# A change to a kernel

A Trainium2 kernel in raw Bass. Each change is traced through the code before it is run; then its result is given, and at the end why.

## The inputs

The reference program's inputs, by name, type and shape:

~~~text
r_ids: int32 [2048, 26]
L0_rec_emb: float32 [125000, 64]
L0_rec_cross_w: float32 [3, 1664]
L0_rec_cross_b: float32 [3, 1664]
L0_rec_w1: float32 [1664, 1024]
L0_rec_b1: float32 [1024]
L0_rec_w2: float32 [1024, 512]
L0_rec_b2: float32 [512]
L0_rec_w3: float32 [512, 256]
L0_rec_b3: float32 [256]
L0_rec_out_w: float32 [1920, 1]
L0_rec_out_b: float32 []
~~~

## The kernel

This version passes the check below.

~~~python
import concourse.bass as bass
from concourse import mybir
from contextlib import ExitStack
def dcn_ranker_kernel(nc, r_ids, emb, cross_w, cross_b, w1, b1, w2, b2, w3, b3, out_w, out_b, out):
    F32 = mybir.dt.float32
    F32R = mybir.dt.float32r
    I32 = mybir.dt.int32
    U8 = mybir.dt.uint8
    ALU = mybir.AluOpType
    ACT = mybir.ActivationFunctionType
    P = 128
    B, F = r_ids.shape
    H, E = emb.shape
    D = F * E
    N1, N2, N3 = w1.shape[1], w2.shape[1], w3.shape[1]
    CROSS = cross_w.shape[0]
    TILES = B // P
    K1, K2, K3 = D // P, N1 // P, N2 // P
    VECS = CROSS + 1
    W1C = N1 + VECS
    FPK = P // E
    SIZES = [4, 3, 4, 2]
    NG = len(SIZES)
    GROUPS = [list(range(sum(SIZES[:g]), sum(SIZES[:g + 1]))) for g in range(NG)]
    assert sum(SIZES) == K1
    LAST_GROUPS = [[0, 1, 2, 3], [4, 5, 6], [7, 8], [12], [9, 10], [11]]
    assert sorted(sum(LAST_GROUPS, [])) == list(range(K1))
    def groups(t):
        return LAST_GROUPS if t == TILES - 1 else GROUPS
    FIRST = GROUPS[0][-1] * FPK + FPK
    QUICK = 2
    LOW_BITS = 2 ** (H.bit_length() - 1) - 1
    SP_TILES = list(range(2, TILES - 1))
    SP_REGS = 32
    SP_FIELD = GROUPS[2][-1] * FPK + 1
    SP_BUFS = 4
    ACT_TILES = [2, 3, 4, 5, 6, 8, 9, 10, 11, 12, 13, 14, 15]
    ACT_FIELD = GROUPS[2][-1] * FPK
    ACT_BUFS = 2
    ACT_FIRST = 16
    ACT_REGS = 32
    ONE_RUNS = [(SP_FIELD, range(2, TILES - 1)), (ACT_FIELD, range(2, 7)), (ACT_FIELD, range(8, 16))]
    AT_ROWS = [(f, t) for f, tiles in ONE_RUNS for t in tiles]
    assert sorted(AT_ROWS) == sorted([(SP_FIELD, t) for t in SP_TILES] + [(ACT_FIELD, t) for t in ACT_TILES])
    ROW = E * 4
    BEYOND = 2 * H * ROW
    emb_bytes = bass.AP(emb.bitcast(U8).tensor, 0, [[BEYOND, 1], [1, BEYOND]])
    def of_pool(t, f):
        return not (t in SP_TILES and f == SP_FIELD or t in ACT_TILES and f == ACT_FIELD)
    def fields(ks):
        return range(ks[0] * FPK, (ks[-1] + 1) * FPK)
    cut = -(-W1C // 3)
    cut += cut % 2
    PIECES = [(0, cut), (cut, W1C - (W1C - cut) // 2), (W1C - (W1C - cut) // 2, W1C)]
    assert all((b - a) % 2 == 0 and 256 <= b - a <= 512 for a, b in PIECES)
    HB = N1 // P // 2
    assert N1 % P == 0 and N2 == 4 * P and N3 <= 512 and NG % 2 == 0 and HB * P <= 512
    PACED = K1 - 1 + K2 - 1
    NOT_PACED = [5, 9, 12]
    BEHIND = [18, 16, 15, 14, 13, 11, 9, 7, 7, 6, 3, 0, -1]
    SLACK = {1: 2}
    assert len(BEHIND) == K1 and BEHIND[0] < PACED
    WIDTH = N1
    W2K, W3K = WIDTH // N2, WIDTH // N3
    LOADS = [("w1", k, 1) for k in range(K1)]
    LOADS += [("w2", k, W2K) for k in range(0, K2, W2K)]
    LOADS += [("w3", k, W3K) for k in range(0, K3, W3K)]
    HI_AHEAD = [range(0, 6), range(6, 12), range(12, 16), range(16, len(LOADS))]
    COPIES = 5
    COPY_WITH = 7
    LO_WHOLE = [4, 9, 12, 16]
    LO_READ = [5, 10, 13, 17]
    assert all(HI_AHEAD[g].stop > max(COPIES - 1, GROUPS[g][0] - 1 + COPY_WITH - 1) for g in range(NG))
    ctx = ExitStack()
    with ctx:
        def sb(name, shape, dt=F32):
            return ctx.enter_context(nc.sbuf_tensor(name, shape, dt))
        def pb(name):
            return ctx.enter_context(nc.psum_tensor(name, [P, 512], F32))
        def sem(name):
            return ctx.enter_context(nc.semaphore(name))
        with nc.sbuf_tensor("w1_raw", [P, K1, W1C], F32) as w1_raw, nc.sbuf_tensor("w2_raw", [P, K2, N2], F32) as w2_raw, \
                nc.sbuf_tensor("w3_raw", [P, K3, N3], F32) as w3_raw:
            pass
        w1_lo, w2_lo, w3_lo = sb("w1_lo", [P, K1, W1C], F32R), sb("w2_lo", [P, K2, N2], F32R), sb("w3_lo", [P, K3, N3], F32R)
        w1_hi, w2_hi, w3_hi = sb("w1_hi", [P, K1, W1C], F32R), sb("w2_hi", [P, K2, N2], F32R), sb("w3_hi", [P, K3, N3], F32R)
        h1, h2, h3 = sb("h1", [P, N1]), sb("h2", [P, N2]), sb("h3", [P, N3])
        b1_rows, b2_rows, b3_rows = sb("b1_rows", [P, N1]), sb("b2_rows", [P, N2]), sb("b3_rows", [P, N3])
        out_w_rows = sb("out_w_rows", [P, N3])
        out_b_rows = sb("out_b_rows", [P, 1])
        x_buf = [sb(f"x_raw{b}", [P, D]) for b in range(2)]
        xT_hi, xT_lo = sb("xT_hi", [P, K1, P], F32R), sb("xT_lo", [P, K1, P], F32R)
        h1T_hi, h1T_lo = sb("h1T_hi", [P, K2, P], F32R), sb("h1T_lo", [P, K2, P], F32R)
        h2T_hi, h2T_lo = sb("h2T_hi", [P, K3, P], F32R), sb("h2T_lo", [P, K3, P], F32R)
        end_row = sb("end_row", [P, E])
        past = sb("past", [P, TILES * F], I32)
        ids = sb("ids", [P, TILES * F], I32)
        idx = sb("idx", [P, TILES * F], I32)
        assert 2 * TILES * F <= N1
        clamped, wrap = b1_rows[:, 0:TILES * F], b1_rows[:, TILES * F:2 * TILES * F]
        ONE_BY_ONE = len(SP_TILES) + len(ACT_TILES)
        assert (SP_BUFS + ACT_BUFS) * E + ONE_BY_ONE <= TILES * F
        sp_rows = [ids[:, i * E:(i + 1) * E].bitcast(F32) for i in range(SP_BUFS)]
        act_rows = [ids[:, (SP_BUFS + j) * E:(SP_BUFS + j + 1) * E].bitcast(F32) for j in range(ACT_BUFS)]
        sp_cols = ids[:, (SP_BUFS + ACT_BUFS) * E:(SP_BUFS + ACT_BUFS) * E + ONE_BY_ONE].bitcast(F32)
        at_bytes = sb("at_bytes", [ONE_BY_ONE, P], I32)
        VR = (2 * CROSS + 1) * K1
        vec_rows = sb("vec_rows", [VR, P])
        vec_cols = sb("vec_cols", [P, VR])
        identity = sb("identity", [P, P])
        identity_r = sb("identity_r", [P, P], F32R)
        ones = sb("ones", [P, P])
        bias_sums = sb("bias_sums", [P, CROSS, K1])
        products = sb("products", [P, K1])
        sums, partials = sb("sums", [P, CROSS]), sb("partials", [P, CROSS])
        consts = sb("consts", [P, CROSS])
        dots = sb("dots", [P, TILES, VECS])
        h3_dots = sb("h3_dots", [P, TILES])
        scale = sb("scale", [P, TILES])
        term = sb("term", [P, TILES])
        logits = sb("logits", [P, TILES])
        result = sb("result", [P, TILES])
        table = sb("table", [P, 1])
        l1_bank = [pb(f"l1_bank{i}") for i in range(3)]
        l2_bank = pb("l2_bank")
        x_bank = [pb(f"x_bank{i}") for i in range(2)]
        assert all(len(ks) * P <= 512 - E for t in (0, TILES - 1) for ks in groups(t)[1::2])
        end_bank = x_bank[1][:, 512 - E:512]
        h_bank = [pb(f"h_bank{i}") for i in range(2)]
        l3_bank = [x_bank[0]] * (TILES - 1) + [h_bank[1]]
        H1_LAST = [h_bank[0], x_bank[0], h_bank[1], x_bank[1]]
        QB = K2 // len(H1_LAST)
        NH = N2 // 2
        L2_LAST, H2_PARTS = [l2_bank, l1_bank[0]], [range(0, K3 // 2)] + [range(k, k + 1) for k in range(K3 // 2, K3)]
        H2_LAST = [h_bank[0], x_bank[0], x_bank[1]]
        assert len(H2_PARTS) == len(H2_LAST)
        HI_BANK = [l2_bank, h_bank[1], h_bank[0]]
        HALF = WIDTH // 2
        def parts(n):
            name, k, m = LOADS[n]
            of = {"w1": (w1_raw, w1_hi, w1_lo), "w2": (w2_raw, w2_hi, w2_lo), "w3": (w3_raw, w3_hi, w3_lo)}[name]
            return [w[:, k:k + m, 0:WIDTH // m] for w in of]
        def half_of(part, i):
            m = part.shape[1]
            return part[:, :, i * HALF:(i + 1) * HALF] if m == 1 else part[:, i * m // 2:(i + 1) * m // 2, :]
        def like(bank, part):
            return bank[:, 0:HALF].rearrange("p (m c) -> p m c", m=part.shape[1])
        def bank_of(n, i):
            place = 2 * n + i
            return HI_BANK[place % len(HI_BANK)], max(place - len(HI_BANK) + 1, 0)
        def splits_done(n):
            return 2 * (n + 1)
        ids_loaded = sem("ids_loaded")
        end_row_loaded = sem("end_row_loaded")
        vecs_loaded = sem("vecs_loaded")
        rows_loaded = sem("rows_loaded")
        weights_loaded = [sem(f"weights_loaded{n}") for n in range(len(LOADS))]
        hi_staged = sem("hi_staged")
        hi_split = sem("hi_split")
        weights_split = sem("weights_split")
        identity_set = sem("identity_set")
        ones_set = sem("ones_set")
        identity_r_set = sem("identity_r_set")
        vecs_transposed = sem("vecs_transposed")
        vec_cols_ready = sem("vec_cols_ready")
        cross_hi_ready = sem("cross_hi_ready")
        cross_ready = sem("cross_ready")
        partials_ready = sem("partials_ready")
        consts_summed = sem("consts_summed")
        consts_ready = sem("consts_ready")
        gathered = [[sem(f"gathered{b}_{g}") for g in range(NG)] for b in range(2)]
        gathered_last = [sem(f"gathered_last{g}") for g in range(len(LAST_GROUPS))]
        idx_ready = sem("idx_ready")
        x_whole = sem("x_whole")
        x_transposed = sem("x_transposed")
        sp_cols_ready = sem("sp_cols_ready")
        sp_cols_transposed = sem("sp_cols_transposed")
        sp_idx_ready = sem("sp_idx_ready")
        sp_landed = [sem(f"sp_landed{i}") for i in range(SP_BUFS)]
        sp_placed = sem("sp_placed")
        act_landed = [sem(f"act_landed{j}") for j in range(ACT_BUFS)]
        act_placed = sem("act_placed")
        xT_hi_ready = sem("xT_hi_ready")
        xT_ready = sem("xT_ready")
        chunk_done = sem("chunk_done")
        l1_done = sem("l1_done")
        h1_ready = sem("h1_ready")
        dots_ready = sem("dots_ready")
        h1_transposed = sem("h1_transposed")
        h1T_hi_ready = sem("h1T_hi_ready")
        h1T_ready = sem("h1T_ready")
        l2_done = sem("l2_done")
        h2_ready = sem("h2_ready")
        h2_transposed = sem("h2_transposed")
        h2T_hi_ready = sem("h2T_hi_ready")
        h2T_ready = sem("h2T_ready")
        l3_done = sem("l3_done")
        h3_ready = sem("h3_ready")
        h3_read = sem("h3_read")
        chained = sem("chained")
        logits_ready = sem("logits_ready")
        result_ready = sem("result_ready")
        stored = sem("stored")
        block = ctx.enter_context(nc.Block())
        @block.sync
        def _(sync):
            sync.dma_start(ids[:, :], r_ids.rearrange("(p t) f -> p (t f)", p=P)).then_inc(ids_loaded, 16)
            for n, (name, k, m) in enumerate(LOADS):
                src = {"w1": w1, "w2": w2, "w3": w3}[name][k * P:(k + m) * P, :].rearrange("(m p) c -> p m c", m=m)
                sync.dma_start(parts(n)[0], src).then_inc(weights_loaded[n], 16)
            sync.wait_ge(sp_idx_ready, 1)
            for i, t in enumerate(SP_TILES):
                if i >= SP_BUFS:
                    sync.wait_ge(sp_placed, i - SP_BUFS + 1)
                for p in range(0, P, SP_REGS):
                    regs = [sync.alloc_register(f"sp_row{i}_{p + j}") for j in range(SP_REGS)]
                    row = AT_ROWS.index((SP_FIELD, t))
                    sync.load(regs, at_bytes[row:row + 1, p:p + SP_REGS])
                    for j, reg in enumerate(regs):
                        at = sync.snap(reg, donate=True, min_val=0, max_val=(2 * H - 1) * ROW)
                        sync.dma_start(sp_rows[i % SP_BUFS][p + j:p + j + 1, :].bitcast(U8),
                                       emb_bytes[:, bass.DynSlice(at, ROW)], bounds_check="skip_entire_dma").then_inc(sp_landed[i % SP_BUFS], 16)
            sync.wait_ge(result_ready, 2)
            sync.dma_start(out[:, 0].rearrange("(p t) -> p t", p=P), result[:, :]).then_inc(stored, 16)
            sync.wait_ge(stored, 16)
        @block.gpsimd
        def _(pool):
            pool.memset(identity[:, :], 0.0).then_inc(identity_set, 1)
            pool.wait_ge(identity_set, 1)
            pool.affine_select(out=identity[:, :], in_=identity[:, :], compare_op=ALU.not_equal, fill=1.0,
                               base=0, pattern=[[-1, P]], channel_multiplier=1).then_inc(identity_set, 1)
            pool.memset(ones[:, :], 1.0).then_inc(ones_set, 1)
            def other_engines_turn(t, f):
                if f == 2 and t > 2:
                    pool.wait_ge(h2_transposed, t - 1)
                if f == 4:
                    pool.wait_ge(x_transposed, NG * (t - 1) + 3)
                if f == 14:
                    pool.wait_ge(l1_done, len(PIECES) * (t - 1) + 1)
                if f == 16:
                    pool.wait_ge(h1_transposed, 2 * t)
                    pool.wait_ge(l3_done, t - 1)
                    pool.wait_ge(x_transposed, NG * t + 1)
                if f == 22:
                    pool.wait_ge(l2_done, t)
            for t in range(TILES):
                for g, ks in enumerate(groups(t)):
                    if t == 0:
                        pool.wait_ge(idx_ready, 1 if g == 0 else 3)
                    if t >= 2:
                        read = next(i for i, old in enumerate(GROUPS) if ks[-1] in old)
                        pool.wait_ge(x_transposed, NG * (t - 2) + read + 1)
                    landed = gathered_last[g] if t == TILES - 1 else gathered[t % 2][g]
                    for f in fields(ks):
                        if t == 0 and f == QUICK:
                            pool.wait_ge(idx_ready, 2)
                        if t == 0 and f == GROUPS[-1][0] * FPK:
                            pool.wait_ge(x_transposed, 1)
                        if t > 0 and f % FPK == 0 and f // FPK not in NOT_PACED:
                            pool.wait_ge(chunk_done, max(1, PACED * t - BEHIND[f // FPK] - SLACK.get(t, 0)))
                        if t > 1:
                            other_engines_turn(t, f)
                        if not of_pool(t, f):
                            continue
                        dst = x_buf[t % 2][:, f * E:(f + 1) * E]
                        rows = bass.IndirectOffsetOnAxis(ap=idx[:, t * F + f:t * F + f + 1], axis=0)
                        pool.indirect_dma_start(out=dst, out_offset=None, in_=emb, in_offset=rows).then_inc(landed, 16)
        @block.scalar
        def _(act):
            act.dma_start(vec_rows[0:CROSS * K1, :], cross_w.rearrange("v (k p) -> (v k) p", p=P)).then_inc(vecs_loaded, 16)
            act.dma_start(vec_rows[CROSS * K1:VECS * K1, :],
                          out_w[0:D, 0].rearrange("(k p) -> k p", p=P)).then_inc(vecs_loaded, 16)
            act.dma_start(vec_rows[VECS * K1:VR, :], cross_b.rearrange("v (k p) -> (v k) p", p=P)).then_inc(vecs_loaded, 16)
            act.dma_start(end_row[:, :], emb[H - 1:H, :].broadcast_to([P, E])).then_inc(end_row_loaded, 16)
            act.wait_ge(ones_set, 1)
            act.activation(table[:, :], ones[:, 0:1], ACT.Sigmoid)
            act.wait_ge(identity_set, 2)
            act.activation(identity_r[:, :], identity[:, :], ACT.Copy).then_inc(identity_r_set, 1)
            def split_hi(n):
                raw, hi, _ = parts(n)
                act.wait_ge(weights_loaded[n], 16)
                act.activation(hi, raw, ACT.Copy).then_inc(hi_split, 1)
            def load_rows():
                act.wait_ge(idx_ready, 3)
                for rows, vec in ((b1_rows, b1), (b2_rows, b2), (b3_rows, b3), (out_w_rows, out_w[D:D + N3, 0]), (out_b_rows, out_b)):
                    act.dma_start(rows[:, :], vec.rearrange("(o n) -> o n", o=1).broadcast_to([P, rows.shape[1]])).then_inc(rows_loaded, 16)
            fetched = [0]
            def fetch(share):
                while share > 0 and fetched[0] < P * len(ACT_TILES):
                    j, p = fetched[0] // P, fetched[0] % P
                    if p == 0 and j >= ACT_BUFS:
                        act.wait_ge(act_placed, j - ACT_BUFS + 1)
                    row, rows = AT_ROWS.index((ACT_FIELD, ACT_TILES[j])), min(share, P - p)
                    regs = [act.alloc_register(f"act_row{j}_{p + i}") for i in range(rows)]
                    act.load(regs, at_bytes[row:row + 1, p:p + rows])
                    for i, reg in enumerate(regs):
                        at = act.snap(reg, donate=True, min_val=0, max_val=(2 * H - 1) * ROW)
                        act.dma_start(act_rows[j % ACT_BUFS][p + i:p + i + 1, :].bitcast(U8),
                                      emb_bytes[:, bass.DynSlice(at, ROW)], bounds_check="skip_entire_dma").then_inc(act_landed[j % ACT_BUFS], 16)
                    fetched[0] += rows
                    share -= rows
            def x_hi(t, g):
                act.wait_ge(x_transposed, NG * t + g + 1)
                ks = groups(t)[g]
                act.activation(xT_hi[:, ks[0]:ks[-1] + 1, :].rearrange("p k b -> p (k b)"),
                               x_bank[g % 2][:, 0:len(ks) * P], ACT.Copy).then_inc(xT_hi_ready, 1)
            def h2_hi_last(t):
                for i, (ks, bank) in enumerate(zip(H2_PARTS, H2_LAST)):
                    act.wait_ge(h2_transposed, t + i + 1)
                    act.activation(h2T_hi[:, ks[0]:ks[-1] + 1, :].rearrange("p k b -> p (k b)"),
                                   bank[:, 0:len(ks) * P], ACT.Relu).then_inc(h2T_hi_ready, 1)
            def h1_hi_last(t):
                for q, bank in enumerate(H1_LAST):
                    act.wait_ge(h1_transposed, 2 * t + q + 1)
                    act.activation(h1T_hi[:, q * QB:(q + 1) * QB, :].rearrange("p k b -> p (k b)"),
                                   bank[:, 0:QB * P], ACT.Relu).then_inc(h1T_hi_ready, 1)
            def first_step():
                for g in range(NG):
                    for n in HI_AHEAD[g]:
                        split_hi(n)
                        if n == 0:
                            cross_hi()
                    if g == 1:
                        load_rows()
                    if g == NG - 1:
                        act.wait_ge(sp_idx_ready, 1)
                        fetch(ACT_FIRST)
                    x_hi(0, g)
                fetch(ACT_REGS - ACT_FIRST)
                while fetched[0] < P * len(ACT_TILES):
                    fetch(ACT_REGS)
            def last_step(t):
                for g in range(2, len(LAST_GROUPS)):
                    x_hi(t, g)
                h1_hi_last(t)
                h2_hi_last(t)
            def cross_hi():
                act.wait_ge(vecs_transposed, 1)
                act.activation(vec_cols[:, :], h_bank[0][:, 0:VR], ACT.Copy).then_inc(vec_cols_ready, 1)
                act.wait_ge(vec_cols_ready, 1)
                act.activation(w1_hi[:, :, N1:W1C], vec_cols[:, 0:VECS * K1].rearrange("p (v k) -> p k v", v=VECS),
                               ACT.Copy).then_inc(cross_hi_ready, 1)
            first_step()
            last_step(TILES - 1)
            act.wait_ge(logits_ready, 1)
            act.activation(result[:, 0:TILES - 1], logits[:, 0:TILES - 1], ACT.Sigmoid).then_inc(result_ready, 1)
            act.wait_ge(h3_read, TILES)
            act.activation(result[:, TILES - 1:TILES], h3_dots[:, TILES - 1:TILES], ACT.Sigmoid,
                           bias=term[:, TILES - 1:TILES]).then_inc(result_ready, 1)
        @block.vector
        def _(dve):
            links = [0]
            def link(instruction):
                links[0] += 1
                instruction.then_inc(chained, 1)
                dve.wait_ge(chained, links[0])
            def split_lo(n):
                raw, _, lo = parts(n)
                for i in range(2):
                    dve.wait_ge(hi_staged, 2 * n + i + 1)
                    half = half_of(raw, i)
                    dve.tensor_tensor(half_of(lo, i), half, like(bank_of(n, i)[0], half),
                                      ALU.subtract).then_inc(weights_split, 1)
            def place(t, g):
                if t in SP_TILES and SP_FIELD // FPK in groups(t)[g]:
                    i = SP_TILES.index(t)
                    dve.wait_ge(sp_landed[i % SP_BUFS], 16 * P * (i // SP_BUFS + 1))
                    dve.tensor_copy(x_buf[t % 2][:, SP_FIELD * E:(SP_FIELD + 1) * E], sp_rows[i % SP_BUFS]).then_inc(sp_placed, 1)
                if t in ACT_TILES and ACT_FIELD // FPK in groups(t)[g]:
                    j = ACT_TILES.index(t)
                    dve.wait_ge(act_landed[j % ACT_BUFS], 16 * P * (j // ACT_BUFS + 1))
                    dve.tensor_copy(x_buf[t % 2][:, ACT_FIELD * E:(ACT_FIELD + 1) * E], act_rows[j % ACT_BUFS]).then_inc(act_placed, 1)
            def make_whole(t, g):
                place(t, g)
                ks = groups(t)[g]
                a, n = ks[0] * FPK, len(ks) * FPK
                if t == TILES - 1:
                    if any(of_pool(t, f) for f in range(a, a + n)):
                        dve.wait_ge(gathered_last[g], 16 * sum(of_pool(t, f) for f in range(a, a + n)))
                else:
                    dve.wait_ge(gathered[t % 2][g], 16 * sum(of_pool(u, f) for u in range(t % 2, t + 1, 2) for f in range(a, a + n)))
                if t in SP_TILES and SP_FIELD in range(a, a + n):
                    dve.wait_ge(sp_placed, SP_TILES.index(t) + 1)
                if t in ACT_TILES and ACT_FIELD in range(a, a + n):
                    dve.wait_ge(act_placed, ACT_TILES.index(t) + 1)
                dve.copy_predicated(x_buf[t % 2][:, a * E:(a + n) * E].rearrange("p (f e) -> p f e", e=E),
                                    past[:, t * F + a:t * F + a + n].rearrange("p (f o) -> p f o", o=1).broadcast_to([P, n, E]),
                                    end_bank.rearrange("p (o e) -> p o e", o=1).broadcast_to([P, n, E])).then_inc(x_whole, 1)
            def x_hi(t, g):
                dve.wait_ge(x_transposed, NG * t + g + 1)
                ks = groups(t)[g]
                dve.tensor_copy(xT_hi[:, ks[0]:ks[-1] + 1, :].rearrange("p k b -> p (k b)"),
                                x_bank[g % 2][:, 0:len(ks) * P]).then_inc(xT_hi_ready, 1)
            def relu_hi(bank, cols, hi, done):
                dve.tensor_scalar(hi, bank[:, 0:cols], 0.0, None, ALU.max).then_inc(done, 1)
            def h1_hi(t, half):
                dve.wait_ge(h1_transposed, 2 * t + half + 1)
                relu_hi(h_bank[half], HB * P, h1T_hi[:, half * HB:(half + 1) * HB, :].rearrange("p k b -> p (k b)"), h1T_hi_ready)
            def h2_hi(t):
                dve.wait_ge(h2_transposed, t + 1)
                relu_hi(h_bank[0], K3 * P, h2T_hi[:, :, :].rearrange("p k b -> p (k b)"), h2T_hi_ready)
            def x_lo(t, g):
                dve.wait_ge(xT_hi_ready, NG * t + g + 1)
                ks = groups(t)[g]
                dve.tensor_tensor(xT_lo[:, ks[0]:ks[-1] + 1, :].rearrange("p k b -> p (k b)"), x_bank[g % 2][:, 0:len(ks) * P],
                                  xT_hi[:, ks[0]:ks[-1] + 1, :].rearrange("p k b -> p (k b)").bitcast(F32),
                                  ALU.subtract).then_inc(xT_ready, 1)
            def relu_lo(bank, cols, hi, lo, done):
                dve.scalar_tensor_tensor(out=lo, in0=bank[:, 0:cols], scalar=0.0, in1=hi.bitcast(F32),
                                         op0=ALU.max, op1=ALU.subtract).then_inc(done, 1)
            def l1_out(t):
                for i, ((a, b), bank) in enumerate(zip(PIECES, l1_bank)):
                    e = min(b, N1)
                    dve.wait_ge(l1_done, len(PIECES) * t + i + 1)
                    dve.tensor_tensor(h1[:, a:e], bank[:, 0:e - a], b1_rows[:, a:e], ALU.add).then_inc(h1_ready, 1)
            def dots_out(t):
                a = PIECES[-1][0]
                dve.tensor_copy(dots[:, t, :],
                                l1_bank[-1][:, N1 - a:W1C - a]).then_inc(dots_ready, 1)
            def l2_out(t):
                dve.wait_ge(l2_done, t + 1)
                dve.tensor_tensor(h2[:, :], l2_bank[:, 0:N2], b2_rows[:, :], ALU.add).then_inc(h2_ready, 1)
            def l2_out_last(t, i):
                ks = H2_PARTS[i]
                bank, first = (L2_LAST[0], 0) if i == 0 else (L2_LAST[1], NH)
                dve.wait_ge(l2_done, t + (1 if i == 0 else 2))
                a, b = ks[0] * P, (ks[-1] + 1) * P
                dve.tensor_tensor(h2[:, a:b], bank[:, a - first:b - first], b2_rows[:, a:b], ALU.add).then_inc(h2_ready, 1)
            def h2_lo_last(t, i):
                ks, bank = H2_PARTS[i], H2_LAST[i]
                dve.wait_ge(h2T_hi_ready, t + i + 1)
                part = slice(ks[0], ks[-1] + 1)
                relu_lo(bank, len(ks) * P, h2T_hi[:, part, :].rearrange("p k b -> p (k b)"),
                        h2T_lo[:, part, :].rearrange("p k b -> p (k b)"), h2T_ready)
            def l3_out(t):
                dve.wait_ge(l3_done, t + 1)
                dve.tensor_tensor(h3[:, :], l3_bank[t][:, 0:N3], b3_rows[:, :], ALU.add).then_inc(h3_ready, 1)
                dve.wait_ge(h3_ready, t + 1)
                dve.scalar_tensor_tensor(out=h3[:, :], in0=h3[:, :], scalar=0.0, in1=out_w_rows[:, :], op0=ALU.max,
                                         op1=ALU.mult, accum_out=h3_dots[:, t:t + 1]).then_inc(h3_read, 1)
            def h1_lo(t):
                for half in range(2):
                    h1_hi(t, half)
                    dve.wait_ge(h1T_hi_ready, 2 * t + half + 1)
                    part = slice(half * HB, (half + 1) * HB)
                    relu_lo(h_bank[half], HB * P, h1T_hi[:, part, :].rearrange("p k b -> p (k b)"),
                            h1T_lo[:, part, :].rearrange("p k b -> p (k b)"), h1T_ready)
            def h1_lo_last(t):
                for q, bank in enumerate(H1_LAST):
                    dve.wait_ge(h1T_hi_ready, 2 * t + q + 1)
                    part = slice(q * QB, (q + 1) * QB)
                    relu_lo(bank, QB * P, h1T_hi[:, part, :].rearrange("p k b -> p (k b)"),
                            h1T_lo[:, part, :].rearrange("p k b -> p (k b)"), h1T_ready)
            def h2_lo(t):
                dve.wait_ge(h2T_hi_ready, t + 1)
                relu_lo(h_bank[0], K3 * P, h2T_hi[:, :, :].rearrange("p k b -> p (k b)"),
                        h2T_lo[:, :, :].rearrange("p k b -> p (k b)"), h2T_ready)
            def cross_consts():
                b = vec_cols[:, VECS * K1:VR].rearrange("p (v k) -> p v k", v=CROSS)
                link(dve.tensor_copy(bias_sums[:, 0, :], b[:, 0, :]))
                for i in range(1, CROSS):
                    link(dve.tensor_tensor(bias_sums[:, i, :], bias_sums[:, i - 1, :], b[:, i, :], ALU.add))
                for i in range(CROSS):
                    link(dve.tensor_tensor_reduce(out=products[:, :], in0=bias_sums[:, i, :],
                                                  in1=vec_cols[:, (i + 1) * K1:(i + 2) * K1], scale=1.0, scalar=0.0,
                                                  op0=ALU.mult, op1=ALU.add, accum_out=sums[:, i:i + 1]))
                dve.tensor_copy(partials[:, :], sums[:, :]).then_inc(partials_ready, 1)
            def cross_logits():
                dve.wait_ge(consts_ready, 1)
                dve.wait_ge(dots_ready, TILES)
                link(dve.tensor_scalar(scale[:, :], dots[:, :, 0], 1.0, None, ALU.add))
                for i in range(1, CROSS):
                    link(dve.tensor_tensor(term[:, :], scale[:, :], dots[:, :, i], ALU.mult))
                    link(dve.scalar_tensor_tensor(out=scale[:, :], in0=term[:, :], scalar=consts[:, i - 1:i],
                                                  in1=scale[:, :], op0=ALU.add, op1=ALU.add))
                link(dve.tensor_tensor(scale[:, :], scale[:, :], dots[:, :, CROSS], ALU.mult))
                link(dve.tensor_scalar(term[:, :], scale[:, :], consts[:, CROSS - 1:CROSS], out_b_rows[:, 0:1], ALU.add, ALU.add))
                dve.wait_ge(h3_read, TILES - 1)
                dve.tensor_tensor(logits[:, 0:TILES - 1], term[:, 0:TILES - 1], h3_dots[:, 0:TILES - 1],
                                  ALU.add).then_inc(logits_ready, 1)
            def first_step():
                split = 0
                for g in range(NG):
                    for n in range(split, LO_WHOLE[g]):
                        split_lo(n)
                        if n == 0:
                            dve.wait_ge(end_row_loaded, 16)
                            link(dve.tensor_copy(end_bank, end_row[:, :]))
                    make_whole(0, g)
                    for n in range(LO_WHOLE[g], LO_READ[g]):
                        split_lo(n)
                    x_lo(0, g)
                    split = LO_READ[g]
                    if g == 0:
                        cross_consts()
                for n in range(split, len(LOADS)):
                    split_lo(n)
                dve.wait_ge(consts_summed, 1)
                dve.tensor_copy(consts[:, :], h_bank[1][:, 0:CROSS]).then_inc(consts_ready, 1)
                dve.wait_ge(rows_loaded, 5 * 16)
                l1_out(0)
                dots_out(0)
                h1_lo(0)
            def step(t):
                make_whole(t, 0)
                x_hi(t, 0)
                x_lo(t, 0)
                l2_out(t - 1)
                make_whole(t, 1)
                x_hi(t, 1)
                x_lo(t, 1)
                h2_hi(t - 1)
                h2_lo(t - 1)
                for g in range(2, NG):
                    make_whole(t, g)
                    x_hi(t, g)
                    x_lo(t, g)
                l1_out(t)
                dots_out(t)
                h1_lo(t)
                l3_out(t - 1)
            def last_step(t):
                make_whole(t, 0)
                x_hi(t, 0)
                x_lo(t, 0)
                l2_out(t - 1)
                h2_hi(t - 1)
                h2_lo(t - 1)
                make_whole(t, 1)
                x_hi(t, 1)
                x_lo(t, 1)
                l3_out(t - 1)
                for g in range(2, len(LAST_GROUPS)):
                    make_whole(t, g)
                    x_lo(t, g)
                l1_out(t)
                h1_lo_last(t)
                dots_out(t)
                cross_logits()
                l2_out_last(t, 0)
                h2_lo_last(t, 0)
                l2_out_last(t, 1)
                l2_out_last(t, 2)
                h2_lo_last(t, 1)
                h2_lo_last(t, 2)
                l3_out(t)
            def to_indices(a, b):
                c, w = clamped[:, a:b], wrap[:, a:b]
                link(dve.tensor_scalar(c, ids[:, a:b], float(-H), float(H - 1), ALU.max, ALU.min))
                link(dve.tensor_scalar(w, c, 0.0, float(H), ALU.is_lt, ALU.mult))
                link(dve.tensor_tensor(idx[:, a:b], c, w, ALU.add))
                if a >= QUICK:
                    link(dve.tensor_scalar(past[:, a:b], ids[:, a:b], float(H), None, ALU.is_ge))
                    link(dve.tensor_scalar(ids[:, a:b], ids[:, a:b], LOW_BITS, None, ALU.bitwise_and))
                    link(dve.copy_predicated(idx[:, a:b], past[:, a:b], ids[:, a:b]))
                dve.sem_inc(idx_ready, 1)
            dve.wait_ge(ids_loaded, 16)
            to_indices(0, QUICK)
            to_indices(QUICK, FIRST)
            to_indices(FIRST, TILES * F)
            link(dve.tensor_scalar(past[:, 0:QUICK], ids[:, 0:QUICK], float(H), None, ALU.is_ge))
            dve.wait_ge(idx_ready, 3)
            copied = 0
            for field, tiles in ONE_RUNS:
                a, b, every = tiles[0] * F + field, tiles[-1] * F + field, tiles.step
                dve.scalar_tensor_tensor(out=sp_cols[:, copied:copied + len(tiles)], in0=past[:, a:b + 1:every * F], scalar=float(H),
                                         in1=idx[:, a:b + 1:every * F], op0=ALU.mult, op1=ALU.add).then_inc(sp_cols_ready, 1)
                copied += len(tiles)
            dve.wait_ge(cross_hi_ready, 1)
            dve.tensor_tensor(w1_lo[:, :, N1:W1C], vec_cols[:, 0:VECS * K1].rearrange("p (v k) -> p k v", v=VECS),
                              w1_hi[:, :, N1:W1C].bitcast(F32), ALU.subtract).then_inc(cross_ready, 1)
            dve.wait_ge(sp_cols_transposed, 1)
            dve.tensor_scalar(at_bytes[:, :], x_bank[1][0:ONE_BY_ONE, 0:P], float(ROW), None, ALU.mult).then_inc(sp_idx_ready, 1)
            first_step()
            for t in range(1, TILES - 1):
                step(t)
            last_step(TILES - 1)
        @block.tensor
        def _(pe):
            def three_passes(bank_of, hi, lo, w_hi, w_lo, k, last_k):
                for n, (x, w) in enumerate(((hi, w_hi), (hi, w_lo), (lo, w_hi))):
                    for bank, a, b in bank_of:
                        done = pe.matmul(bank[:, 0:b - a], x[:, k, :], w[:, k, a:b],
                                         start=(k == 0 and n == 0), stop=(k == last_k and n == 2))
                return done
            def transpose_x(t, g):
                if NG * t + g >= 2:
                    pe.wait_ge(xT_ready, NG * t + g - 1)
                ks = groups(t)[g]
                pe.wait_ge(x_whole, NG * t + g + 1)
                if g == 0 and t > 1:
                    pe.wait_ge(h3_ready, t - 1)
                for i, k in enumerate(ks):
                    done = pe.transpose(x_bank[g % 2][:, i * P:(i + 1) * P], x_buf[t % 2][:, k * P:(k + 1) * P], identity[:, :])
                done.then_inc(x_transposed, 1)
            def copy_hi(n):
                if n >= len(LOADS):
                    return
                pe.wait_ge(hi_split, n + 1)
                for i in range(2):
                    bank, free_at = bank_of(n, i)
                    if free_at > 0:
                        pe.wait_ge(weights_split, free_at)
                    half = half_of(parts(n)[1], i)
                    pe.matmul(bank[:, 0:HALF], identity_r[:, :], half.rearrange("p m c -> p (m c)"),
                              start=True, stop=True).then_inc(hi_staged, 1)
            def l1(t, g, part=slice(None), first=False):
                ks, last = groups(t)[g][part], groups(t)[-1][-1]
                if not ks:
                    return
                if ks[0] == 0 and t > 0:
                    pe.wait_ge(dots_ready, t)
                pe.wait_ge(xT_ready, NG * t + g + 1)
                for k in ks:
                    if first:
                        pe.wait_ge(weights_split, splits_done(k))
                        pe.wait_ge(hi_split, k + 1)
                    if k != last:
                        three_passes([(l1_bank[i], a, b) for i, (a, b) in enumerate(PIECES)],
                                     xT_hi, xT_lo, w1_hi, w1_lo, k, last).then_inc(chunk_done, 1)
                    else:
                        for i, (a, b) in enumerate(PIECES):
                            three_passes([(l1_bank[i], a, b)], xT_hi, xT_lo, w1_hi, w1_lo, k, last).then_inc(l1_done, 1)
                    if first:
                        copy_hi(k + COPY_WITH)
            def h1_chunks(t, bank, ks):
                for i, k in enumerate(ks):
                    piece = next(n for n, (a, b) in enumerate(PIECES) if (k + 1) * P <= b)
                    pe.wait_ge(h1_ready, len(PIECES) * t + piece + 1)
                    done = pe.transpose(bank[:, i * P:(i + 1) * P], h1[:, k * P:(k + 1) * P], identity[:, :])
                done.then_inc(h1_transposed, 1)
            def transpose_h1(t):
                if t > 0:
                    pe.wait_ge(h2T_ready, t)
                for half in range(2):
                    h1_chunks(t, h_bank[half], range(half * HB, (half + 1) * HB))
            def transpose_h1_last(t):
                pe.wait_ge(h3_ready, t)
                for q, bank in enumerate(H1_LAST):
                    h1_chunks(t, bank, range(q * QB, (q + 1) * QB))
            def l2(t, ks):
                pe.wait_ge(h1T_ready, 2 * t + 1 + ks[-1] // HB)
                if t == 0:
                    last = LOADS.index(("w2", ks[-1] // W2K * W2K, W2K))
                    pe.wait_ge(weights_split, splits_done(last))
                    pe.wait_ge(hi_split, last + 1)
                for k in ks:
                    done = three_passes([(l2_bank, 0, N2)], h1T_hi, h1T_lo, w2_hi, w2_lo, k, K2 - 1)
                    done.then_inc(l2_done if k == K2 - 1 else chunk_done, 1)
            def l2_last(t, half, ks):
                for k in ks:
                    if half == 0 and k % QB == 0:
                        pe.wait_ge(h1T_ready, 2 * t + 1 + k // QB)
                    for n, (x, w) in enumerate(((h1T_hi, w2_hi), (h1T_hi, w2_lo), (h1T_lo, w2_hi))):
                        done = pe.matmul(L2_LAST[half][:, 0:NH], x[:, k, :], w[:, k, half * NH:(half + 1) * NH],
                                         start=(k == 0 and n == 0), stop=(k == K2 - 1 and n == 2))
                    if k == K2 - 1:
                        done.then_inc(l2_done, 1)
            def transpose_h2(t):
                if t == 0:
                    pe.wait_ge(weights_split, splits_done(len(LOADS) - 1))
                pe.wait_ge(h2_ready, t + 1)
                for i in range(K3):
                    done = pe.transpose(h_bank[0][:, i * P:(i + 1) * P], h2[:, i * P:(i + 1) * P], identity[:, :])
                done.then_inc(h2_transposed, 1)
            def transpose_h2_last(t, i):
                pe.wait_ge(h2_ready, t + i + 1)
                for j, k in enumerate(H2_PARTS[i]):
                    done = pe.transpose(H2_LAST[i][:, j * P:(j + 1) * P], h2[:, k * P:(k + 1) * P], identity[:, :])
                done.then_inc(h2_transposed, 1)
            def l3(t, ks=range(0, K3), part=0):
                if t == 0:
                    pe.wait_ge(weights_split, splits_done(len(LOADS) - 1))
                    pe.wait_ge(hi_split, len(LOADS))
                pe.wait_ge(h2T_ready, t + part + 1)
                for k in ks:
                    done = three_passes([(l3_bank[t], 0, N3)], h2T_hi, h2T_lo, w3_hi, w3_lo, k, K3 - 1)
                if k == K3 - 1:
                    done.then_inc(l3_done, 1)
            BODY, LAST = slice(0, -1), slice(-1, None)
            def ahead(t):
                return 1 if t >= TILES - 2 else 2
            def first_step():
                for n in range(COPIES):
                    copy_hi(n)
                transpose_x(0, 0)
                for n in range(COPIES, COPY_WITH):
                    copy_hi(n)
                for g in range(NG):
                    l1(0, g, BODY, first=True)
                    if g < NG - 1:
                        transpose_x(0, g + 1)
                    l1(0, g, LAST, first=True)
                pe.wait_ge(ones_set, 1)
                pe.wait_ge(partials_ready, 1)
                pe.wait_ge(weights_split, splits_done(len(LOADS) - 1))
                pe.matmul(h_bank[1][:, 0:CROSS], ones[:, :], partials[:, :], start=True, stop=True).then_inc(consts_summed, 1)
                pe.wait_ge(consts_ready, 1)
                transpose_h1(0)
            def begin(t):
                l2(t - 1, range(0, HB))
                transpose_x(t, 0)
                l2(t - 1, range(HB, K2))
                l1(t, 0, slice(0, 1))
                transpose_h2(t - 1)
                l1(t, 0, slice(1, -ahead(t)))
                transpose_x(t, 1)
                l1(t, 0, slice(-ahead(t), None))
            def step(t):
                begin(t)
                for g in range(1, NG):
                    l1(t, g, slice(0, -ahead(t)))
                    if g < NG - 1:
                        transpose_x(t, g + 1)
                    l1(t, g, slice(-ahead(t), None))
                transpose_h1(t)
                l3(t - 1)
            def last_step(t):
                begin(t)
                l3(t - 1)
                l1(t, 1, BODY)
                pe.wait_ge(h3_ready, t)
                transpose_x(t, 2)
                l1(t, 1, LAST)
                transpose_x(t, 3)
                l1(t, 2)
                transpose_x(t, 4)
                l1(t, 3)
                l1(t, 4, BODY)
                transpose_x(t, 5)
                l1(t, 4, LAST)
                l1(t, 5)
                transpose_h1_last(t)
                l2_last(t, 0, range(0, K2))
                l2_last(t, 1, range(0, K2 // 2))
                transpose_h2_last(t, 0)
                l2_last(t, 1, range(K2 // 2, K2))
                l3(t, H2_PARTS[0][:1])
                transpose_h2_last(t, 1)
                transpose_h2_last(t, 2)
                l3(t, H2_PARTS[0][1:])
                l3(t, H2_PARTS[1], 1)
                l3(t, H2_PARTS[2], 2)
            pe.wait_ge(identity_set, 2)
            pe.wait_ge(vecs_loaded, 3 * 16)
            pe.transpose(h_bank[0][:, 0:VR], vec_rows[:, :], identity[0:VR, 0:VR]).then_inc(vecs_transposed, 1)
            pe.wait_ge(cross_ready, 1)
            pe.wait_ge(sp_cols_ready, len(ONE_RUNS))
            pe.transpose(x_bank[1][0:ONE_BY_ONE, 0:P], sp_cols, identity[:, :]).then_inc(sp_cols_transposed, 1)
            pe.wait_ge(sp_idx_ready, 1)
            pe.wait_ge(identity_r_set, 1)
            first_step()
            for t in range(1, TILES - 1):
                step(t)
            last_step(TILES - 1)
_INS = ["r_ids", "L0_rec_emb", "L0_rec_cross_w", "L0_rec_cross_b", "L0_rec_w1", "L0_rec_b1", "L0_rec_w2", "L0_rec_b2",
        "L0_rec_w3", "L0_rec_b3", "L0_rec_out_w", "L0_rec_out_b"]
def kernel(**inputs):
    import numpy as _np
    import concourse.bacc as _bacc
    from concourse import mybir as _mybir
    from concourse.bass_utils import run_bass_kernel_spmd as _run
    nc = _bacc.Bacc("TRN2", target_bir_lowering=False, num_devices=1)
    arrays, args = {}, []
    for name in _INS:
        a = _np.ascontiguousarray(inputs[name])
        if a.ndim == 0:
            a = a.reshape(1)
        arrays[f"in_{name}"] = a
        args.append(nc.dram_tensor(f"in_{name}", a.shape, _mybir.dt.from_np(a.dtype), kind="ExternalInput").ap())
    rows = inputs["r_ids"].shape[0]
    args.append(nc.dram_tensor("out_0", (rows, 1), _mybir.dt.float32, kind="ExternalOutput").ap())
    dcn_ranker_kernel(nc, *args)
    r = _run(nc, [arrays], core_ids=[0])
    return r.results[0]["out_0"]
~~~

## The check

Each version is built for the chip and then run in the instruction-level simulator with its race detector on. The run must end, and the outputs must be finite and agree with the reference within bounds. A version can fail by a data race, a semaphore race, a deadlock, NaN or inf, wrong values, a read of memory that it has not written, or a refusal by the build. The simulator fills memory that was never written with NaN and refuses most reads of bytes that still belong to an earlier tile. The race detector takes semaphore waits and drains, with what follows from them, as order. Queue order serves between TensorE's matmuls and transposes, except in the row-tile case below; on another engine it does not order a compute instruction's write after an earlier compute instruction's read, whatever the distance. It also counts as data races, when nothing orders them, two engines on one PSUM bank and 32-partition quadrant, reads included; two matmuls from different row tiles of one tiling mode into one bank and quadrant; and two Pool instructions in which different Q7 cores both read or both write the same 16 partitions, the cores being counted from each operand's start partition. A wait on an engine's compute instruction covers its earlier compute instructions. Most reads of SBUF or PSUM bytes last written under another tensor's name are refused, padding included.

## Change 1, to the kernel above

~~~diff
--- before.py
+++ after.py
@@ -127,9 +127,12 @@
         assert all(len(ks) * P <= 512 - E for t in (0, TILES - 1) for ks in groups(t)[1::2])
         end_bank = x_bank[1][:, 512 - E:512]
         h_bank = [pb(f"h_bank{i}") for i in range(2)]
-        l3_bank = [x_bank[0]] * (TILES - 1) + [h_bank[1]]
+        EARLY = range(1, TILES - 3)
+        l3_bank = [h_bank[1] if t + 1 in EARLY else x_bank[0] for t in range(TILES - 1)] + [h_bank[1]]
         H1_LAST = [h_bank[0], x_bank[0], h_bank[1], x_bank[1]]
-        QB = K2 // len(H1_LAST)
+        QUARTERS = len(H1_LAST)
+        QB = K2 // QUARTERS
+        assert HB % QB == 0
         NH = N2 // 2
         L2_LAST, H2_PARTS = [l2_bank, l1_bank[0]], [range(0, K3 // 2)] + [range(k, k + 1) for k in range(K3 // 2, K3)]
         H2_LAST = [h_bank[0], x_bank[0], x_bank[1]]
@@ -238,7 +241,7 @@
                 if f == 14:
                     pool.wait_ge(l1_done, len(PIECES) * (t - 1) + 1)
                 if f == 16:
-                    pool.wait_ge(h1_transposed, 2 * t)
+                    pool.wait_ge(h1_transposed, QUARTERS * t)
                     pool.wait_ge(l3_done, t - 1)
                     pool.wait_ge(x_transposed, NG * t + 1)
                 if f == 22:
@@ -311,7 +314,7 @@
                                    bank[:, 0:len(ks) * P], ACT.Relu).then_inc(h2T_hi_ready, 1)
             def h1_hi_last(t):
                 for q, bank in enumerate(H1_LAST):
-                    act.wait_ge(h1_transposed, 2 * t + q + 1)
+                    act.wait_ge(h1_transposed, QUARTERS * t + q + 1)
                     act.activation(h1T_hi[:, q * QB:(q + 1) * QB, :].rearrange("p k b -> p (k b)"),
                                    bank[:, 0:QB * P], ACT.Relu).then_inc(h1T_hi_ready, 1)
             def first_step():
@@ -393,9 +396,11 @@
                                 x_bank[g % 2][:, 0:len(ks) * P]).then_inc(xT_hi_ready, 1)
             def relu_hi(bank, cols, hi, done):
                 dve.tensor_scalar(hi, bank[:, 0:cols], 0.0, None, ALU.max).then_inc(done, 1)
-            def h1_hi(t, half):
-                dve.wait_ge(h1_transposed, 2 * t + half + 1)
-                relu_hi(h_bank[half], HB * P, h1T_hi[:, half * HB:(half + 1) * HB, :].rearrange("p k b -> p (k b)"), h1T_hi_ready)
+            def h1_quarter(q):
+                return h_bank[q * QB // HB][:, q * QB % HB * P:(q * QB % HB + QB) * P]
+            def h1_hi(t, q):
+                dve.wait_ge(h1_transposed, QUARTERS * t + q + 1)
+                relu_hi(h1_quarter(q), QB * P, h1T_hi[:, q * QB:(q + 1) * QB, :].rearrange("p k b -> p (k b)"), h1T_hi_ready)
             def h2_hi(t):
                 dve.wait_ge(h2_transposed, t + 1)
                 relu_hi(h_bank[0], K3 * P, h2T_hi[:, :, :].rearrange("p k b -> p (k b)"), h2T_hi_ready)
@@ -439,15 +444,15 @@
                 dve.scalar_tensor_tensor(out=h3[:, :], in0=h3[:, :], scalar=0.0, in1=out_w_rows[:, :], op0=ALU.max,
                                          op1=ALU.mult, accum_out=h3_dots[:, t:t + 1]).then_inc(h3_read, 1)
             def h1_lo(t):
-                for half in range(2):
-                    h1_hi(t, half)
-                    dve.wait_ge(h1T_hi_ready, 2 * t + half + 1)
-                    part = slice(half * HB, (half + 1) * HB)
-                    relu_lo(h_bank[half], HB * P, h1T_hi[:, part, :].rearrange("p k b -> p (k b)"),
+                for q in range(QUARTERS):
+                    h1_hi(t, q)
+                    dve.wait_ge(h1T_hi_ready, QUARTERS * t + q + 1)
+                    part = slice(q * QB, (q + 1) * QB)
+                    relu_lo(h1_quarter(q), QB * P, h1T_hi[:, part, :].rearrange("p k b -> p (k b)"),
                             h1T_lo[:, part, :].rearrange("p k b -> p (k b)"), h1T_ready)
             def h1_lo_last(t):
                 for q, bank in enumerate(H1_LAST):
-                    dve.wait_ge(h1T_hi_ready, 2 * t + q + 1)
+                    dve.wait_ge(h1T_hi_ready, QUARTERS * t + q + 1)
                     part = slice(q * QB, (q + 1) * QB)
                     relu_lo(bank, QB * P, h1T_hi[:, part, :].rearrange("p k b -> p (k b)"),
                             h1T_lo[:, part, :].rearrange("p k b -> p (k b)"), h1T_ready)
@@ -499,8 +504,8 @@
                 dve.tensor_copy(consts[:, :], h_bank[1][:, 0:CROSS]).then_inc(consts_ready, 1)
                 dve.wait_ge(rows_loaded, 5 * 16)
                 l1_out(0)
+                h1_lo(0)
                 dots_out(0)
-                h1_lo(0)
             def step(t):
                 make_whole(t, 0)
                 x_hi(t, 0)
@@ -515,10 +520,13 @@
                     make_whole(t, g)
                     x_hi(t, g)
                     x_lo(t, g)
+                    if g == 2 and t in EARLY:
+                        l3_out(t - 1)
                 l1_out(t)
+                h1_lo(t)
                 dots_out(t)
-                h1_lo(t)
-                l3_out(t - 1)
+                if t not in EARLY:
+                    l3_out(t - 1)
             def last_step(t):
                 make_whole(t, 0)
                 x_hi(t, 0)
@@ -624,7 +632,7 @@
                     if first:
                         copy_hi(k + COPY_WITH)
             def h1_chunks(t, bank, ks):
-                for i, k in enumerate(ks):
+                for i, k in enumerate(ks, ks[0] % HB if t < TILES - 1 else 0):
                     piece = next(n for n, (a, b) in enumerate(PIECES) if (k + 1) * P <= b)
                     pe.wait_ge(h1_ready, len(PIECES) * t + piece + 1)
                     done = pe.transpose(bank[:, i * P:(i + 1) * P], h1[:, k * P:(k + 1) * P], identity[:, :])
@@ -632,25 +640,28 @@
             def transpose_h1(t):
                 if t > 0:
                     pe.wait_ge(h2T_ready, t)
-                for half in range(2):
-                    h1_chunks(t, h_bank[half], range(half * HB, (half + 1) * HB))
+                if t in EARLY:
+                    pe.wait_ge(h3_ready, t)
+                for q in range(QUARTERS):
+                    h1_chunks(t, h_bank[q * QB // HB], range(q * QB, (q + 1) * QB))
             def transpose_h1_last(t):
                 pe.wait_ge(h3_ready, t)
                 for q, bank in enumerate(H1_LAST):
                     h1_chunks(t, bank, range(q * QB, (q + 1) * QB))
             def l2(t, ks):
-                pe.wait_ge(h1T_ready, 2 * t + 1 + ks[-1] // HB)
                 if t == 0:
                     last = LOADS.index(("w2", ks[-1] // W2K * W2K, W2K))
                     pe.wait_ge(weights_split, splits_done(last))
                     pe.wait_ge(hi_split, last + 1)
                 for k in ks:
+                    if k % QB == 0:
+                        pe.wait_ge(h1T_ready, QUARTERS * t + k // QB + 1)
                     done = three_passes([(l2_bank, 0, N2)], h1T_hi, h1T_lo, w2_hi, w2_lo, k, K2 - 1)
                     done.then_inc(l2_done if k == K2 - 1 else chunk_done, 1)
             def l2_last(t, half, ks):
                 for k in ks:
                     if half == 0 and k % QB == 0:
-                        pe.wait_ge(h1T_ready, 2 * t + 1 + k // QB)
+                        pe.wait_ge(h1T_ready, QUARTERS * t + 1 + k // QB)
                     for n, (x, w) in enumerate(((h1T_hi, w2_hi), (h1T_hi, w2_lo), (h1T_lo, w2_hi))):
                         done = pe.matmul(L2_LAST[half][:, 0:NH], x[:, k, :], w[:, k, half * NH:(half + 1) * NH],
                                          start=(k == 0 and n == 0), stop=(k == K2 - 1 and n == 2))
@@ -710,11 +721,14 @@
                 begin(t)
                 for g in range(1, NG):
                     l1(t, g, slice(0, -ahead(t)))
+                    if g == 1 and t in EARLY:
+                        l3(t - 1)
                     if g < NG - 1:
                         transpose_x(t, g + 1)
                     l1(t, g, slice(-ahead(t), None))
                 transpose_h1(t)
-                l3(t - 1)
+                if t not in EARLY:
+                    l3(t - 1)
             def last_step(t):
                 begin(t)
                 l3(t - 1)
~~~

### Trace

1. The hunks in order.
- `EARLY = range(1, TILES - 3)`. `l3_bank` becomes `h_bank[1]` for most tiles. `QUARTERS` and an assert on `HB % QB` are added.
- Pool at `f == 16`: the wait on `h1_transposed` is scaled to `QUARTERS * t`.
- ACT `h1_hi_last`: the same scaling.
- DVE `h1_quarter` and `h1_hi(t, q)`: reads of 2-chunk slices of `h_bank`.
- DVE `h1_lo` loops over quarters, and `h1_lo_last` is rescaled.
- DVE `first_step` and `step`: `dots_out` moves after `h1_lo`. `l3_out(t - 1)` moves to g == 2 for EARLY tiles.
- PE `h1_chunks`: start offset `ks[0] % HB`. `transpose_h1` goes by quarters with an added `h3_ready` wait.
- PE `l2` waits per quarter, `l2_last` is rescaled, and `l3(t - 1)` moves to g == 1 for EARLY tiles.

2. Sizes. `LO_READ` ending at 17, `SIZES` summing to 13 and ACT tiles up to 15 fit K1 = 13, TILES = 16, N1 = 1024, N2 = 512, N3 = 256, CROSS = 3. Then K2 = 8, HB = 4, QB = 2, QUARTERS = 4 and W1C = 1028. `cut` is 344, so PIECES are (0,344), (344,686), (686,1028). EARLY is 1..12. `l3_bank[t]` is `h_bank[1]` for t = 0..11 and 15, and `x_bank[0]` for 12..14. The assert 4 % 2 == 0 holds.

3. Semaphore counts. Each tile 0..14 raises `h1_transposed`, `h1T_hi_ready` and `h1T_ready` by 4, so tile t starts at 4t. The last tile adds four more through `H1_LAST`. Pool at tile t wants 4t, which is all of tile t-1. `l2` waits at k = 0, 2, 4, 6 for 4t+1 to 4t+4. `l2_last` begins at 4·15+1 = 61. All thresholds match the producers.

4. Does the early `l3` deadlock? PE at t = 5: `begin(5)`, `l1(5,1,0:-2)`, then `l3(4)` waiting for `h2T_ready` 5. DVE supplies that by `h2_lo(4)`, which follows `x_lo(5,1)`. DVE needs `x_transposed` 4·5+2 and `h2_transposed` 5, both raised in `begin(5)`. DVE `l3_out(4)` waits for `l3_done` 5 after `x_lo(5,2)`, and PE issued `l3(4)` before `transpose_x(5,2)`. No cycle appears.

5. Is `h_bank[1]` free for `l3(t-1)`? Its prior readers are DVE's quarters 2 and 3 of tile t-1. PE passed `pe.wait_ge(h1T_ready, QUARTERS * t + k // QB + 1)` for k = 6 in `l2(t-1)`, which covers the last `relu_lo`. At t = 1 the consts read came earlier still. In the other direction, `transpose_h1(t)` waits for `h3_ready` t, raised by the bank-reading add in `l3_out(t-1)`. Closed both ways.

6. The boundary at t = 13. `l3_out(11)` ran in step 12, making `h3_ready` 12, which `transpose_x(13,0)` wants. `l3(12)` runs after `transpose_h1(13)` into `x_bank[0]`, whose last reader `x_lo(13,2)` was covered by the `xT_ready` wait in `l1(13,2)`. `transpose_x(14,0)` wants `h3_ready` 13, raised at the end of DVE step 13. Consistent.

7. Moved `dots_out`. It reads `l1_bank[2]` after `h1_lo`. PE's next write there is `l1(t+1, 0)`, guarded by `pe.wait_ge(dots_ready, t)`. `l2(t)` does not wait for `dots_ready`, and from `h1_lo` DVE reaches `dots_out` without PE help beyond the transposes. The order holds.

8. Layout of the quarters. DVE: q = 0 is `h_bank[0][:, 0:256]`, q = 1 is `h_bank[0][:, 256:512]`, and q = 2, 3 are the same columns of `h_bank[1]`. PE: `enumerate(ks, ks[0] % HB)` starts at 0, 2, 0, 2, so the columns agree. Values would be correct.

9. What holds PE's write of quarter 1 away from DVE's read of quarter 0, both in `h_bank[0]`? Take t = 0. PE transposes k = 0, 1 after `h1_ready` 1 (128 and 256 are ≤ 344), raises `h1_transposed` to 1 and goes on at once. For k = 2, 3 (384 and 512 need b = 686) the only wait is `h1_ready` 2. DVE finishes the three adds of `l1_out`, then `dve.wait_ge(h1_transposed, QUARTERS * t + q + 1)` wants 1 and `relu_hi(h1_quarter(0), ...)` reads columns 0..255.

10. Could either side be ordered indirectly? The `h1_ready` 2 wait puts PE after DVE's second add, but not after `h1_hi(0, 0)`. DVE's wait for 1 covers only PE's k = 0, 1. The later count of 2 is awaited in `h1_hi(0, 1)`, after both reads of quarter 0. PE has no `h1T_ready` wait inside `transpose_h1`; its `h2T_ready` and `h3_ready` waits precede the loop and concern older data. The two accesses are therefore unordered.

11. The columns are disjoint, but the bank and all four quadrants are the same. The Trainium skill's PSUM page states that a TensorE write and a VectorE read on one bank × quadrant collide even at disjoint columns, and that guarding must be by bank × quadrant. The check counts this pair.

12. Again in `h_bank[1]`: k = 6, 7 (quarter 3) wait only for `h1_ready` 3t+3, while DVE reads quarter 2 after `h1_transposed` 4t+3. Here DVE's last add gates k = 5 as well, so quarter 2's signal comes after all adds and quarter 3's transposes follow immediately. The overlap is real in time. The removed form gave each half its own bank and signalled after all four chunks, so it had no such pair; `H1_LAST` still uses four banks.

13. Ranking. Semaphore counts, deadlock, the `l3` bank swap and the values all close. The unordered PE write and DVE read inside `h_bank[0]` and `h_bank[1]` stand on every tile 0..14, first at tile 0. The forecast is a PSUM bank data race found in the first `transpose_h1`.

Verdict before the run: it fails with a data race (chance of passing: 4 in 100).

### Result

The version failed with a data race.

~~~text
PsumBankConflict: PSUM bank conflict (core 0): DVE READ(h_bank0) and the earlier PE WRITE(h_bank0) both use PSUM bank 6, partitions 0-31, and nothing orders them: the earlier instruction is PE instruction #173 and engine DVE is only synchronized with PE instructions through #171.
Prior Instruction I-6526 :  PE Matmult wait:S[h1_ready]>=2 out=[dt.float32@h_bank0_set+384:[[512, 128], [1, 128]]] in=[dt.float32@identity_set:[[128, 128], [1, 128]], dt.float32@h1_set+384:[[1024, 128], [1, 128]]] start_tensor_calc=True stop_tensor_calc=True is_transpose=True tile_size=(128, 128) tile_position=(0, 0)  update:S[h1_transposed]++1
Current Instruction I-5268 : DVE TensorScalarPtr wait:S[h1_transposed]>=1 out=[dt.float32r@h1T_hi_set:[[1024, 128], [1, 256]]] in=[dt.float32@h_bank0_set:[[512, 128], [1, 256]], 0] op0=AluOpType.max reverse0=False op1=AluOpType.bypass reverse1=False apply_transpose=False is_tensor_scalar_addr=False is_scalar_tensor_tensor=False is_tensor_tensor_scan=False negate_second_output=False  update:S[h1T_hi_ready]++1
~~~

## Trying a fix

Steps 9 and 10 found this pair. PE instruction #173 transposes chunk 3 into `h_bank0` from column 384 after `h1_ready` 2; DVE, synchronized only through #171 by `h1_transposed` 1, reads quarter 0 in bank 6. Each quarter needs its own bank, as `H1_LAST` gives; the late `l3` then needs a wait on quarter 1.

~~~diff
--- before.py
+++ after.py
@@ -398,5 +398,5 @@
                 dve.tensor_scalar(hi, bank[:, 0:cols], 0.0, None, ALU.max).then_inc(done, 1)
             def h1_quarter(q):
-                return h_bank[q * QB // HB][:, q * QB % HB * P:(q * QB % HB + QB) * P]
+                return H1_LAST[q][:, 0:QB * P]
             def h1_hi(t, q):
                 dve.wait_ge(h1_transposed, QUARTERS * t + q + 1)
@@ -633,5 +633,5 @@
                         copy_hi(k + COPY_WITH)
             def h1_chunks(t, bank, ks):
-                for i, k in enumerate(ks, ks[0] % HB if t < TILES - 1 else 0):
+                for i, k in enumerate(ks):
                     piece = next(n for n, (a, b) in enumerate(PIECES) if (k + 1) * P <= b)
                     pe.wait_ge(h1_ready, len(PIECES) * t + piece + 1)
@@ -643,6 +643,6 @@
                 if t in EARLY:
                     pe.wait_ge(h3_ready, t)
-                for q in range(QUARTERS):
-                    h1_chunks(t, h_bank[q * QB // HB], range(q * QB, (q + 1) * QB))
+                for q, bank in enumerate(H1_LAST):
+                    h1_chunks(t, bank, range(q * QB, (q + 1) * QB))
             def transpose_h1_last(t):
                 pe.wait_ge(h3_ready, t)
@@ -729,4 +729,5 @@
                 transpose_h1(t)
                 if t not in EARLY:
+                    pe.wait_ge(h1T_ready, QUARTERS * t + 2)
                     l3(t - 1)
             def last_step(t):
~~~

Four quarters now use four banks. `l1` has waited for the last `x_lo` before they are written, and `l2` waits for quarters 1 and 3 before `transpose_x` reuses `x_bank`. Columns 0 to 255 spare `end_bank`. At tiles 13 and 14 the new wait orders `l3` after quarter 1's reads; DVE reaches those before `l3_out`, so no cycle appears. The main risk is a second fault from the moved `l3`, hidden behind tile 0. Chance of passing: 88 in 100.

The patched version passed the check.

The pass bears out the cause and, for the four hunks together, the new banks; the patched version was not run on a chip. It cures the fault: no quarter is written into a bank where an earlier quarter may still be read. "Each quarter needs its own bank" is too strong, since a wait for the reads would also do. At tiles 13 and 14, `l3(t - 1)` gives up its overlap with the quarter 1 reads. No hunk is proven alone.

## Why change 1 failed

The deciding rule, bank × quadrant whatever the columns, comes from the Trainium skill's PSUM page. Before the change each half had its own bank and was signalled once, after all its chunks, so PE never wrote a bank while DVE could be reading it. The page measures such an overlap on trn2 as `PSUM_COLLISION`, with readers mostly getting wrong data. A chip would be harmed whenever the two coincide in time (not run).

The trace in hindsight. The forecast was right, by the true cause. Steps 9 to 11 decided it, and they hold. Step 2 inferred TILES, N3 and CROSS; the message supports N1 = 1024 and that k = 3 waits on the second piece. Step 12's "The overlap is real in time" is a guess about timing, which no run shows. The result settles the doubt of step 10 about indirect order. The failing run stopped before the deadlock claim of step 4 and the tile 13 boundary of step 6. The patched version ran through both and passed, but at tiles 13 and 14 with an added wait before `l3`.

To carry over. When a completion signal is split into smaller parts so that the reader starts sooner, check that the writer's next part goes to another PSUM bank or other quadrants, or waits for the reader, because disjoint columns of one bank and quadrant still collide.
